# A change to a kernel

A Trainium2 kernel in raw Bass. Each change is traced through the code before it is run; then its result is given, and at the end why.

## The inputs

From the reference program:

~~~python
kernel_name = 'mk_xattn_ffn_d4_seqx_r4_135bb7'
~~~

The reference program's inputs, by name, type and shape:

~~~text
x: float32 [16, 112, 256]
ctx_1024: float32 [16, 375, 256]
mask_BxSxS2_bk1: bool [16, 112, 375]
mask_Bx1xS2_ik0: int32 [16, 1, 375]
L0_xattn_Wk: float32 [256, 256]
L0_xattn_bk: float32 [256]
L0_xattn_Wq: float32 [256, 256]
L0_xattn_bq: float32 [256]
L0_xattn_Wc: float32 [256, 256]
L0_xattn_bc: float32 [256]
L0_ffn_Wr: float32 [256, 8]
L0_ffn_W1: float32 [8, 256, 1024]
L0_ffn_b1: float32 [8, 1024]
L0_ffn_W2: float32 [8, 1024, 256]
L0_ffn_b2: float32 [8, 256]
L1_xattn_Wq: float32 [256, 16, 64]
L1_xattn_Wk: float32 [256, 16, 64]
L1_xattn_Wv: float32 [256, 16, 64]
L1_xattn_Wo: float32 [16, 64, 256]
L1_xattn_proj: float32 [128, 64]
L1_ffn_w1: float32 [8, 256, 128]
L1_ffn_b1: float32 [8, 128]
L1_ffn_w2: float32 [8, 128, 256]
L1_ffn_b2: float32 [8, 256]
L1_ffn_centroids: float32 [8, 256]
L1_ffn_w_route: float32 [8, 256]
L2_xattn_Wq: float32 [256, 1024]
L2_xattn_Wk: float32 [256, 1024]
L2_xattn_Wv: float32 [256, 1024]
L2_xattn_Wo: float32 [1024, 256]
L2_xattn_bo: float32 [256]
L2_ffn_rw1: float32 [256, 256]
L2_ffn_rb1: float32 [256]
L2_ffn_rw2: float32 [256, 8]
L2_ffn_rb2: float32 [8]
L2_ffn_ew1: float32 [8, 256, 512]
L2_ffn_eb1: float32 [8, 512]
L2_ffn_ew2: float32 [8, 512, 256]
L2_ffn_eb2: float32 [8, 256]
L3_xattn_Wq: float32 [256, 256]
L3_xattn_bq: float32 [256]
L3_xattn_Wk: float32 [256, 256]
L3_xattn_bk: float32 [256]
L3_xattn_Wv: float32 [256, 256]
L3_xattn_bv: float32 [256]
L3_xattn_Wo: float32 [256, 256]
L3_xattn_bo: float32 [256]
L3_ffn_Wg: float32 [256, 8]
L3_ffn_bg: float32 [8]
L3_ffn_W1: float32 [8, 256, 256]
L3_ffn_b1: float32 [8, 256]
L3_ffn_W2: float32 [8, 256, 256]
L3_ffn_b2: float32 [8, 256]
~~~

## The kernel

This version passes the check below. Parts that the changes do not touch are left out, as marked.

~~~python
from contextlib import ExitStack
import numpy as np
import concourse.bass as bass
from concourse import mybir
F32 = mybir.dt.float32
F16 = mybir.dt.float16
U32 = mybir.dt.uint32
ALU = mybir.AluOpType
ACT = mybir.ActivationFunctionType
AX = mybir.AxisListType
B, S, D = 16, 112, 256
SK, KT, KP = 375, 3, 125
DC = D // 128
H = 16
# ... lines 15 to 21 left out
HI, LO = 0, 1
PARTS = ((LO, HI), (HI, LO), (HI, HI))
WS = 64.0
BIG = 1e30
class Mem:
# ... lines 27 to 34 left out
    def sb(self, name, shape, dt=F32):
        return self.stack.enter_context(self.nc.sbuf_tensor(f"{self.tag}_{name}", shape, dt))
    def bank(self, name):
        return self.stack.enter_context(self.nc.psum_tensor(f"{self.tag}_{name}", [128, 512], F32))
    def sem(self, name):
        self.sems.append(self.nc.alloc_semaphore(f"{self.tag}_{name}"))
        return self.sems[-1]
def wait_for(eng, sem, value):
    if not isinstance(value, int) or value > 0:
        eng.wait_ge(sem, value)
def chunked(w):
    return w.rearrange("(c p) m -> p c m", p=128)
def load_phase(nc, x, X, ident, iota8, zero, zeroed, cleared, xg):
    with ExitStack() as st:
        m = Mem(nc, st, "load")
        x_in, blank, made = m.sem("x_in"), m.sem("blank"), m.sem("made")
# ... lines 51 to 69 left out
def layernorm_phase(nc, tag, X, XT, ident, xn=None, fetch=None, prepare=None):
    HB = B // 2
    with ExitStack() as st:
# ... lines 73 to 79 left out
        xn = m.sb("xn", [S, B, D]) if xn is None else xn
        banks = [m.bank(f"b{i}") for i in range(8)]
        stats_done, mv_done, std_done, rstd_done = (m.sem(n) for n in ("stats", "mv", "std", "rstd"))
        xn_done, turned, evacuated, eps_done = (m.sem(n) for n in ("xn", "turned", "evac", "eps"))
        with nc.Block() as block:
            if fetch is not None:
# ... lines 86 to 88 left out
            if prepare is not None:
# ... lines 90 to 93 left out
            def _(dve):
# ... lines 95 to 103 left out
                def normalise(i):
                    dve.wait_ge(rstd_done, i + 1)
                    for b in range(i * HB, (i + 1) * HB):
                        dve.tensor_scalar(xn[:, b, :], X[:, b, :], mean_var[:, b, 0:1], rstd[:, b:b + 1],
                                          ALU.subtract, ALU.mult).then_inc(xn_done, 1)
# ... lines 109 to 116 left out
            def _(act):
# ... lines 118 to 123 left out
                for g in range(G):
                    for c in range(DC):
                        act.wait_ge(turned, g * DC + c + 1)
                        act.copy(XT[:, c, g * GW:(g + 1) * GW], banks[g * DC + c][:, 0:GW]).then_inc(evacuated, 1)
# ... lines 128 to 138 left out
def attention_phase(nc, tag, X, XT, ident, ctxT, Wq, Wk, Wo, bo, bq=None, bk=None, Wv=None, bv=None,
# ... lines 140 to 146 left out
    VN = min(VW, 512)
    kv = [("q", c, 0) for c in range(C)] + [("k", c, 0) for c in range(C)]
    if Wv is not None:
        kv += [("v", j, n) for j in range(KT) for n in range(VW // VN)]
# ... lines 151 to 154 left out
    with ExitStack() as st:
# ... lines 156 to 158 left out
        wv = m.sb("wv", [128, DC, VW]) if Wv is not None else None
        wo = m.sb("wo", [128, NB, D])
        bqT = m.sb("bqT", [128, C]) if bq is not None else None
        bkT = m.sb("bkT", [128, C]) if bk is not None else None
        bv_bc = m.sb("bv_bc", [128, VW]) if bv is not None else None
# ... lines 164 to 169 left out
        v = m.sb("v", [KP, 2, KT, VW])
# ... lines 171 to 174 left out
        PT = m.sb("PT", [KP, 2, KT, S])
        yT = m.sb("yT", [128, 2, NB, S])
        if mask is not None:
# ... lines 178 to 180 left out
        weights_in, zeroed, heads_made = m.sem("weights_in"), m.sem("zeroed"), m.sem("heads_made")
        kc_in = [m.sem("kc_in0"), m.sem("kc_in1")]
        v_in = [m.sem("v_in0"), m.sem("v_in1")]
        mask_in = [m.sem("mask_in0"), m.sem("mask_in1")]
        mask_made = m.sem("mask_made")
        projected, evacuated, q_made = m.sem("projected"), m.sem("evacuated"), m.sem("q_made")
        scored, least_done, exp_done, inv_done, P_done = (
            m.sem(n) for n in ("scored", "least", "exp", "inv", "P_done"))
        turned, PT_done, av_done, y_done, out_done, x_done = (
            m.sem(n) for n in ("turned", "PT_done", "av", "y", "out", "x_done"))
        pool_waited, dve_waited, biased = m.sem("pool_waited"), m.sem("dve_waited"), m.sem("biased")
        half = NB // 2
        n_weights = 4 + (Wv is not None) + (bq is not None) + (bk is not None) + (bv is not None)
# ... lines 194 to 201 left out
        first = lambda b: isinstance(b, int) and b == 0
        last = lambda b: isinstance(b, int) and b == B - 1
        def units(h):
            return range(h * per_step, min((h + 1) * per_step, NP)) if h < 12 else ()
        def load(sp, b, u):
            sp.dma_start(kc[:, u, :, :], ctxT[b].rearrange("(c p) s -> p c s", p=128)).then_inc(kc_in[u], 16)
            if ctx is not None:
                if not (isinstance(b, int) and b < 2):
                    sp.wait_ge(av_done, H * (b - 1))
                sp.dma_start(v[:, u, :, :], ctx[b].rearrange("(j p) d -> p j d", p=KP)).then_inc(v_in[u], 16)
            if mask is not None:
                src = mask[b] if mask_kind == "per_query" else mask[b].to_broadcast([S, SK])
                sp.dma_start(mask_raw[:, u, :], src).then_inc(mask_in[u], 16)
        def fetch(sp):
# ... lines 216 to 225 left out
            if Wv is not None:
                sp.dma_start(wv[:, :, :], chunked(Wv)).then_inc(weights_in, 16)
            if bq is not None:
                sp.dma_start(bqT[:, :], bq).then_inc(weights_in, 16)
            if bk is not None:
                sp.dma_start(bkT[:, :], bk).then_inc(weights_in, 16)
            if bv is not None:
# ... lines 233 to 252 left out
        with nc.Block() as block:
            @block.sync
            def _(sp):
                def body(b, u):
                    sp.wait_ge(projected, NP * (b - 1))
                    if mask is not None:
# ... lines 259 to 264 left out
            def _(pool):
                def spread_q(b, u, c):
                    pool.wait_ge(evacuated, NP * b + c + 1)
                    pool.tensor_tensor(q[:, u, c * HC:(c + 1) * HC, :],
                                       q_raw[:, u, c, :].unsqueeze(1).to_broadcast([128, HC, S]),
                                       head_of[:, :].unsqueeze(2).to_broadcast([128, HC, S]),
                                       ALU.mult).then_inc(q_made, 1)
                def scale_P(b, u, h):
                    pool.wait_ge(inv_done, H * b + h + 1)
                    pool.sem_inc(pool_waited, 1)
                    pool.tensor_scalar(P[:, h % 4, :], P[:, h % 4, :], inv[:, u, h:h + 1], 1.0,
                                       ALU.mult, ALU.mult).then_inc(P_done, 1)
                def body(b, u):
                    for h in range(H):
                        if h == 12:
                            pool.tensor_tensor(X[:, b, :], X[:, b, :], bo_bc[:, :], ALU.add).then_inc(biased, 1)
                        for n in units(h):
# ... lines 282 to 295 left out
            def _(act):
                def evacuate(b, u, n):
# ... lines 298 to 300 left out
                    if kind == "q" and hd == 16:
                        if not first(b):
# ... lines 303 to 305 left out
                    elif kind == "q":
                        act.mul(q[0:64, u, 2 * c, :], src[0:64, 0:S], scale)
                        act.mul(q[64:128, u, 2 * c + 1, :], src[64:128, 0:S], scale).then_inc(evacuated, 1)
                    elif kind == "k" and bk is not None:
                        act.activation(k[:, u, c, :], src[:, 0:SK], ACT.Identity,
                                       bias=bkT[:, c:c + 1]).then_inc(evacuated, 1)
                    elif kind == "k":
                        act.copy(k[:, u, c, :], src[:, 0:SK]).then_inc(evacuated, 1)
                    elif bv is None:
                        act.copy(v[:, u, c, w * VN:(w + 1) * VN], src[0:KP, 0:VN]).then_inc(evacuated, 1)
                def exp(b, u, h):
                    act.wait_ge(least_done, H * b + h + 1)
                    if not (first(b) and h < 4):
                        act.wait_ge(turned, H * b + h - 3)
                    src = s_bank[h % 2][0:S, 0:SK] if mask is None else masked[:, h % 2, :]
                    act.activation(P[:, h % 4, :], src, ACT.Exp, bias=least[:, u, h:h + 1], scale=-1.0,
                                   accum_out=total[:, u, h:h + 1]).then_inc(exp_done, 1)
                def take_y(b, u, hf):
                    act.wait_ge(av_done, H * b + 8 * hf + 8)
                    if not (first(b) or (isinstance(b, int) and b == 1)) and hf == 0:
                        act.wait_ge(out_done, b - 1)
                    act.copy(yT[:, u, hf * half:(hf + 1) * half, :],
                             y_bank[hf][:, 0:half * S].rearrange("p (n s) -> p n s", n=half)).then_inc(y_done, 1)
                def body(b, u):
                    for h in range(H):
# ... lines 331 to 334 left out
                        if not last(b):
                            for n in units(h):
                                if not (kv[n][0] == "v" and bv is not None):
                                    evacuate(b + 1, 1 - u, n)
                        if h == 1 and not first(b):
# ... lines 340 to 345 left out
                for n in range(NP):
                    if not (kv[n][0] == "v" and bv is not None):
# ... lines 348 to 353 left out
            def _(dve):
                def make_mask(b, u):
                    dve.wait_ge(mask_in[u], 16 * (b // 2) + 16 if isinstance(b, int) else (b - u) * 8 + 16)
                    if mask_kind == "per_query":
                        dve.tensor_scalar(mask_add[:, u, :], mask_raw[:, u, :], BIG, None, ALU.mult).then_inc(mask_made, 1)
                    else:
                        dve.tensor_scalar(mask_add[:, u, :], mask_raw[:, u, :], 0, BIG, ALU.is_equal,
                                          ALU.mult).then_inc(mask_made, 1)
                def value_bias(b, u, n):
                    _, j, w = kv[n]
                    dve.wait_ge(projected, NP * b + n + 1)
                    dve.tensor_tensor(v[:, u, j, w * VN:(w + 1) * VN], p_bank[n % 2][0:KP, 0:VN],
                                      bv_bc[0:KP, w * VN:(w + 1) * VN], ALU.add).then_inc(evacuated, 1)
                def least_of(b, u, h):
                    dve.wait_ge(scored, H * b + h + 1)
                    if mask is None:
# ... lines 370 to 374 left out
                    if not (first(b) and h < 2):
# ... lines 376 to 382 left out
                def take_PT(b, u, h):
                    dve.wait_ge(turned, H * b + h + 1)
                    if not (first(b) and h < 2):
                        dve.wait_ge(av_done, H * b + h - 1)
                    dve.tensor_copy(PT[:, h % 2, :, :],
                                    t_bank[h % 2][0:KP, 0:KT * S].rearrange("p (j s) -> p j s", j=KT)).then_inc(PT_done, 1)
# ... lines 389 to 392 left out
                def body(b, u):
                    for h in range(H):
                        if mask is not None and h == 2 and not last(b):
# ... lines 396 to 404 left out
                        if not last(b):
                            for n in units(h):
                                if kv[n][0] == "v" and bv is not None:
                                    value_bias(b + 1, 1 - u, n)
                        take_PT(b, u, h)
                        if h == 13 and not first(b):
# ... lines 411 to 413 left out
                if mask is not None:
                    make_mask(0, 0)
                for n in range(NP):
                    if kv[n][0] == "v" and bv is not None:
# ... lines 418 to 426 left out
            def _(pe):
                def project(b, u, n):
                    kind, c, w = kv[n]
                    out = p_bank[n % 2]
                    if n == 0:
                        pe.wait_ge(kc_in[u], 16 * (b // 2) + 16 if isinstance(b, int) else (b - u) * 8 + 16)
                        if not first(b):
                            pe.wait_ge(evacuated, NP * b)
                        if not first(b) and not (isinstance(b, int) and b == 1):
                            pe.wait_ge(x_done, b)
                    elif kind == "v" and bv is not None and kv[n - 1][0] == "k":
# ... lines 438 to 440 left out
                    for i in range(DC):
# ... lines 442 to 447 left out
                        else:
                            mm = pe.matmul(out[0:KP, 0:VN], kc[:, u, i, c * KP:(c + 1) * KP],
                                           wv[:, i, w * VN:(w + 1) * VN], start=i == 0, stop=i == DC - 1)
                    mm.then_inc(projected, 1)
                def score(b, u, h):
# ... lines 453 to 456 left out
                    if not (first(b) and h < 2):
                        pe.wait_ge(exp_done if mask is None else least_done, H * b + h - 1)
                    pe.matmul(s_bank[h % 2][0:S, 0:SK], q[:, u, h, :], k[:, u, h // HC, :],
                              start=True, stop=True).then_inc(scored, 1)
                def turn(b, u, h):
                    pe.wait_ge(P_done, H * b + h + 1)
                    if not (first(b) and h < 2):
                        pe.wait_ge(PT_done, H * b + h - 1)
                    for j in range(KT):
                        mm = pe.transpose(t_bank[h % 2][0:KP, j * S:(j + 1) * S],
                                          P[:, h % 4, j * KP:(j + 1) * KP], ident[0:S, 0:S])
                    mm.then_inc(turned, 1)
                def weigh(b, u, h):
                    pe.wait_ge(PT_done, H * b + h + 1)
                    if h == 0 and ctx is not None:
                        pe.wait_ge(v_in[u], 16 * (b // 2) + 16 if isinstance(b, int) else (b - u) * 8 + 16)
                    if h % 8 == 0 and not first(b):
                        pe.wait_ge(y_done, 2 * b - 1 + h // 8)
                    p0, blk = step * (h % HB), (h % 8) // HB
                    for j in range(KT):
                        mm = pe.matmul(y_bank[h // 8][p0:p0 + hd, blk * S:(blk + 1) * S],
                                       v[:, u, j, h * hd:(h + 1) * hd], PT[:, h % 2, j, :],
                                       start=j == 0, stop=j == KT - 1)
                    mm.then_inc(av_done, 1)
                def out_product(b, u):
                    pe.wait_ge(y_done, 2 * b + 2)
                    if last(b):
                        pe.wait_ge(x_done, 2 + B - 1)
                    else:
                        pe.wait_ge(evacuated, NP * B if isinstance(b, int) and b == B - 2 else NP * (b + 3))
                    for n in range(NB):
                        mm = pe.matmul(p_bank[1][0:S, 0:D], yT[:, u, n, :], wo[:, n, :], start=n == 0, stop=n == NB - 1)
                    mm.then_inc(out_done, 1)
                def body(b, u):
                    for h in range(H):
                        if h < H - 3:
                            score(b, u, h + 3)
                        elif not last(b):
                            score(b + 1, 1 - u, h + 3 - H)
                        todo = list(units(h)) if not last(b) else []
                        if todo:
                            project(b + 1, 1 - u, todo.pop(0))
                        turn(b, u, h)
                        if h > 0:
                            weigh(b, u, h - 1)
                        elif not first(b):
                            weigh(b - 1, 1 - u, H - 1)
                        for n in todo:
                            project(b + 1, 1 - u, n)
                        if h == 13 and not first(b):
                            out_product(b - 1, 1 - u)
                pe.wait_ge(weights_in, 16 * n_weights)
                pe.wait_ge(x_done, 2)
                for n in range(NP):
                    project(0, 0, n)
                for h in range(3):
                    score(0, 0, h)
                bodies(pe, body)
                weigh(B - 1, 1, H - 1)
                out_product(B - 1, 1)
def linear_attention_phase(nc, tag, X, XT, ident, ctxT, WqT, WkT, projT, Wv, Wo):
    DH, M, EPS = 64, 128, 1e-3
    RATIO = 1.0 / float(np.sqrt(M))
    NPAIR = H // 2
    KN = H * M // 512
    VN = H * DH // 512
    VC = DH + 1
    units = [("k", j, n) for j in range(KT) for n in range(KN)] + \
            [("v", j, n) for j in range(KT) for n in range(VN)] + [("q", g, 0) for g in range(H // 4)]
    NU, NK, NV = len(units), KT * KN, KT * VN
    with ExitStack() as st:
        m = Mem(nc, st, tag)
        wkf = m.sb("wkf", [128, 2, DC, H * M], F16)
        wv16 = m.sb("wv16", [128, 2, DC, H * DH], F16)
        wqf = m.sb("wqf", [128, DC, H * M])
        wv = m.sb("wv", [128, DC, H * DH])
        wo = m.sb("wo", [128, NPAIR, D])
        kc = m.sb("kc", [128, 2, DC, SK])
        kc16 = m.sb("kc16", [128, 2, 2, DC, SK], F16)
        kvs = m.sb("kvs", [128, H, VC])
        rden = m.sb("rden", [128, 4 * S])
        attT = m.sb("attT", [128, NPAIR, S])
        fold_in, proj_zero, proj_in, folded, fold_evac = (
# ... lines 540 to 545 stand in the diff
        kvs_done, kvs_evac, nd_done, rden_done, att_done, out_done, x_done = (
            m.sem(n) for n in ("kvs_done", "kvs_evac", "nd", "rden", "att", "out", "x_done"))
        with ExitStack() as st2:
            m2 = Mem(nc, st2, tag + "_fold")
            wT = m2.sb("wT", [128, 2, NPAIR, D])
            pp = m2.sb("pp", [128, 2 * M])
            def fetch(sp):
                sp.dma_start(wT[:, 0, :, :], chunked(WkT)).then_inc(fold_in, 16)
                sp.dma_start(wT[:, 1, :, :], chunked(WqT)).then_inc(fold_in, 16)
                sp.wait_ge(proj_zero, 1)
                sp.dma_start(pp[0:DH, 0:M], projT).then_inc(proj_in, 16)
                sp.dma_start(pp[DH:2 * DH, M:2 * M], projT).then_inc(proj_in, 16)
                sp.dma_start(wv[:, :, :], chunked(Wv)).then_inc(weights_in, 16)
                sp.dma_start(wo[:, :, :], chunked(Wo)).then_inc(weights_in, 16)
                sp.dma_start(kc[:, 0, :, :], ctxT[0].rearrange("(c p) s -> p c s", p=128)).then_inc(kc_in[0], 16)
                sp.dma_start(kc[:, 1, :, :], ctxT[1].rearrange("(c p) s -> p c s", p=128)).then_inc(kc_in[1], 16)
            def prepare(pool):
                pool.memset(pp[:, :], 0.0).then_inc(proj_zero, 1)
            layernorm_phase(nc, tag + "n", X, XT, ident, fetch=fetch, prepare=prepare)
            u_bank = [m.bank(f"u{i}") for i in range(4)]
            kvs_bank = [m.bank("kvs0"), m.bank("kvs1")]
            num_bank, den_bank = m.bank("num"), m.bank("den")
            with nc.Block() as block:
                @block.tensor
                def _(pe):
                    pe.wait_ge(fold_in, 32)
                    pe.wait_ge(proj_in, 32)
                    n = 0
                    for w in range(2):
                        for pr in range(NPAIR):
                            for c in range(DC):
                                if n >= 4:
                                    pe.wait_ge(fold_evac, n - 3)
                                    pe.wait_ge(fold_low, min(n - 3, NPAIR * DC))
                                pe.matmul(u_bank[n % 4][:, 0:2 * M], wT[:, w, pr, c * 128:(c + 1) * 128], pp[:, :],
                                          start=True, stop=True).then_inc(folded, 1)
                                n += 1
                @block.scalar
                def _(act):
                    n = 0
                    for w in range(2):
                        for pr in range(NPAIR):
                            for c in range(DC):
                                act.wait_ge(folded, n + 1)
                                cols = slice(pr * 2 * M, (pr + 1) * 2 * M)
                                act.mul(wkf[:, HI, c, cols] if w == 0 else wqf[:, c, cols], u_bank[n % 4][:, 0:2 * M],
                                        RATIO * WS if w == 0 else RATIO).then_inc(fold_evac, 1)
                                n += 1
                    act.wait_ge(weights_in, 32)
                    act.mul(wv16[:, HI, :, :], wv[:, :, :], WS).then_inc(fold_evac, 1)
                    act.wait_ge(fold_evac, n + 1)
                @block.vector
                def _(dve):
                    n = 0
                    for pr in range(NPAIR):
                        for c in range(DC):
                            dve.wait_ge(fold_evac, n + 1)
                            cols = slice(pr * 2 * M, (pr + 1) * 2 * M)
                            dve.scalar_tensor_tensor(wkf[:, LO, c, cols], u_bank[n % 4][:, 0:2 * M], RATIO * WS,
                                                     wkf[:, HI, c, cols], ALU.mult, ALU.subtract).then_inc(fold_low, 1)
                            n += 1
# ... lines 607 to 614 stand in the diff
            with eng.Fori(0, (B - 2) // 2) as i:
                body(i * 2 + 1, 1)
                body(i * 2 + 2, 0)
            body(B - 1, 1)
        first = lambda b: isinstance(b, int) and b == 0
        last = lambda b: isinstance(b, int) and b == B - 1
        with nc.Block() as block:
            @block.sync
            def _(sp):
                def body(b, u):
                    sp.wait_ge(kc_split, b - 1)
                    sp.dma_start(kc[:, u, :, :], ctxT[b].rearrange("(c p) s -> p c s", p=128)).then_inc(kc_in[u], 16)
                with sp.Fori(1, B // 2) as i:
                    body(i * 2, 0)
# ... lines 629 to 640 stand in the diff
                bodies(pool, body)
            @block.scalar
            def _(act):
                def high(b, u):
                    act.wait_ge(kc_in[u], 16 * (b // 2) + 16 if isinstance(b, int) else (b - u) * 8 + 16)
                    if not (isinstance(b, int) and b < 2):
                        act.wait_ge(unit_done, NU * (b - 2) + NK + NV)
                    act.copy(kc16[:, u, HI, :, :], kc[:, u, :, :]).then_inc(kc_hi, 1)
# ... lines 649 to 658 stand in the diff
                        act.wait_ge(kvs_done, 4 * b + g + 1)
                        act.copy(kvs[:, 4 * g:4 * g + 4, :],
                                 kvs_bank[g % 2][:, 0:4 * VC].rearrange("p (h d) -> p h d", d=VC)).then_inc(kvs_evac, 1)
                high(0, 0)
                bodies(act, body)
# ... lines 664 to 669 stand in the diff
                def divide(b, u, hf):
                    dve.wait_ge(nd_done, 2 * b + hf + 1)
                    if not (first(b) and hf == 0):
                        dve.wait_ge(att_done, 2 * b + hf)
                    dve.reciprocal(rden[:, :], den_bank[:, 0:4 * S]).then_inc(rden_done, 1)
                    dve.wait_ge(rden_done, 2 * b + hf + 1)
                    dve.tensor_tensor(attT[:, 4 * hf:4 * hf + 4, :], num_bank[:, 0:4 * S].rearrange("p (n s) -> p n s", s=S),
                                      rden[:, :].rearrange("p (n s) -> p n s", s=S), ALU.mult).then_inc(att_done, 1)
                def add_out(b):
                    dve.wait_ge(out_done, b + 1)
                    dve.tensor_tensor(X[:, b, :], num_bank[0:S, 0:D], X[:, b, :], ALU.add).then_inc(x_done, 1)
                def body(b, u):
                    for n in range(NK):
# ... lines 683 to 692 stand in the diff
                bodies(dve, body)
                divide(B - 1, 1, 0)
                divide(B - 1, 1, 1)
                add_out(B - 1)
                dve.wait_ge(x_done, B)
            @block.tensor
            def _(pe):
                def evacuated(b, n):
                    if n < 0:
                        b, n = b - 1, n + NU
                    kind = units[n][0]
# ... lines 704 to 710 stand in the diff
                    kind, j, w = units[n]
                    if n == 0:
                        pe.wait_ge(kc_split, b + 1)
                    if not (first(b) and n < 4):
                        evacuated(b, n - 4)
                    out = u_bank[(u * NU + n) % 4]
                    if kind == "q":
                        for hh in range(4):
                            h = 4 * j + hh
                            for c in range(DC):
                                mm = pe.matmul(out[:, hh * S:(hh + 1) * S], wqf[:, c, h * M:(h + 1) * M],
                                               XT[:, c, bass.ds(b * S, S)], start=c == 0, stop=c == DC - 1)
                    else:
                        wt = wkf if kind == "k" else wv16
                        n_mm = 0
                        for a, z in PARTS:
                            for c in range(DC):
                                mm = pe.matmul(out[0:KP, 0:512], kc16[:, u, a, c, j * KP:(j + 1) * KP],
                                               wt[:, z, c, w * 512:(w + 1) * 512], start=n_mm == 0,
                                               stop=n_mm == len(PARTS) * DC - 1)
# ... lines 731 to 738 stand in the diff
                        elif not first(b):
# ... lines 740 to 748 stand in the diff
                    pe.wait_ge(q_evac, 4 * b + 2 * hf + 2)
                    if not first(b) or hf == 1:
                        pe.wait_ge(att_done, 2 * b + hf)
                    if hf == 0 and not first(b):
                        pe.wait_ge(x_done, b)
                    for pr in range(4):
                        for which in range(2):
                            for side in range(2):
                                h = 8 * hf + 2 * pr + side
                                lhs = kvs[:, h, 0:DH] if which == 0 else kvs[:, h, DH:VC].to_broadcast([128, DH])
                                mm = pe.matmul((num_bank, den_bank)[which][side * DH:(side + 1) * DH, pr * S:(pr + 1) * S],
                                               lhs, qp[:, u, h, :], start=True, stop=True)
                    mm.then_inc(nd_done, 1)
                def out_product(b):
                    pe.wait_ge(att_done, 2 * b + 2)
                    for n in range(NPAIR):
                        mm = pe.matmul(num_bank[0:S, 0:D], attT[:, n, :], wo[:, n, :], start=n == 0, stop=n == NPAIR - 1)
                    mm.then_inc(out_done, 1)
                def body(b, u):
                    for n in range(NK):
                        if n == NK // 2 and not first(b):
                            num_den(b - 1, 1 - u, 0)
                        unit(b, u, n)
                    if not first(b):
                        num_den(b - 1, 1 - u, 1)
                    for n in range(NK, NK + NV):
                        unit(b, u, n)
                    if not first(b):
                        out_product(b - 1)
                    for n in range(NK + NV, NU):
                        unit(b, u, n)
                    sum_keys(b, u)
# ... lines 781 to 787 stand in the diff
                out_product(B - 1)
def router_phase(nc, tag, X, XT, gates, ident, iota8, kind, b2, Wr=None, bias=None, cent=None,
                 rw1=None, rb1=None, hots=None, weights=None, xn=None, add_xn=False):
    LW = 2 * E if kind == "cos" else E
    with ExitStack() as st:
        m = Mem(nc, st, tag)
        wr = m.sb("wr", [128, DC, LW])
        b2s = m.sb("b2s", [E, D])
        logits = m.sb("logits", [S, B, E])
        best = m.sb("best", [S, B, 8])
        where = m.sb("where", [S, B, 8], U32)
        wheref = m.sb("wheref", [S, B, 8])
        hot = m.sb("hot", [S, B, E])
        hot1 = m.sb("hot1", [S, B, E]) if hots is None else hots[0]
        hot2 = m.sb("hot2", [S, B, E]) if hots is None or kind != "two" else hots[1]
        ex = m.sb("ex", [S, B, E])
        total = m.sb("total", [S, B])
        gT = m.sb("gT", [E, B, S])
        weights_in, added, logits_done, link, exp_done, sub_done, gates_done = (
            m.sem(n) for n in ("weights_in", "added", "logits", "link", "exp", "sub", "gates"))
        gt_turned, gt_evac, out_done, x_done = (m.sem(n) for n in ("gt", "gt_evac", "out", "x_done"))
        c_sq, c_norm, c_scaled, c_turned, c_in, x_sq, x_norm = (
            m.sem(n) for n in ("c_sq", "c_norm", "c_scaled", "c_turned", "c_in", "x_sq", "x_norm"))
        hid, hid_evac = m.sem("hid"), m.sem("hid_evac")
        n_in = 2
        if bias is not None:
            bias_bc = m.sb("bias_bc", [S, E])
            n_in += 1
        if kind == "cos":
            cn = m.sb("cn", [E, D])
            cjunk = m.sb("cjunk", [E, D])
            cstat = m.sb("cstat", [E, 3])
            xjunk = m.sb("xjunk", [S, 2, D])
            xstat = m.sb("xstat", [S, 3, B])
            both = m.sb("both", [S, B, LW])
            n_in += 1
        if kind == "two":
            w1 = m.sb("w1", [128, DC, D])
            b1 = m.sb("b1", [128, DC])
            hidden = m.sb("hidden", [128, DC, B * S])
            n_in += 2
        def fetch(sp):
            sp.dma_start(b2s[:, :], b2).then_inc(weights_in, 16)
            sp.dma_start(wr[:, :, LW - E:LW], chunked(Wr)).then_inc(weights_in, 16)
            if bias is not None:
                sp.dma_start(bias_bc[:, :], bias.unsqueeze(0).to_broadcast([S, E])).then_inc(weights_in, 16)
            if kind == "cos":
                sp.dma_start(cn[:, :], cent).then_inc(weights_in, 16)
            if kind == "two":
                sp.dma_start(w1[:, :, :], chunked(rw1)).then_inc(weights_in, 16)
                sp.dma_start(b1[:, :], rb1).then_inc(weights_in, 16)
        layernorm_phase(nc, tag + "n", X, XT, ident, xn=xn, fetch=fetch)
        bank = m.bank("logits_ps")
        gt_bank = [m.bank(f"gt{i}") for i in range(4)]
        ob = [m.bank(f"ob{i}") for i in range(2)]
        extra = m.bank("extra")
        with nc.Block() as block:
            if add_xn:
                @block.gpsimd
                def _(pool):
                    for t in range(B):
                        pool.tensor_tensor(X[:, t, :], X[:, t, :], xn[:, t, :], ALU.add).then_inc(added, 1)
            @block.tensor
            def _(pe):
                pe.wait_ge(weights_in, 16 * n_in)
                if kind == "cos":
                    pe.wait_ge(c_scaled, 1)
                    for c in range(DC):
                        mm = pe.transpose(extra[:, c * E:(c + 1) * E], cn[:, c * 128:(c + 1) * 128], ident[0:E, 0:E])
                    mm.then_inc(c_turned, 1)
                    pe.wait_ge(c_in, 1)
                    for t in range(B):
                        if t >= 2:
                            pe.wait_ge(x_sq, t - 1)
                        for c in range(DC):
                            mm = pe.transpose(ob[t % 2][0:S, c * 128:(c + 1) * 128], XT[:, c, t * S:(t + 1) * S], ident[:, :])
                        mm.then_inc(out_done, 1)
                src = XT
                if kind == "two":
                    src = hidden
# ... lines 868 to 897 left out
            def _(act):
                if kind == "cos":
# ... lines 900 to 902 left out
                    act.copy(wr[:, :, 0:E], extra[:, 0:DC * E].rearrange("p (c e) -> p c e", e=E)).then_inc(c_in, 1)
# ... lines 904 to 919 left out
                for g in range(G):
                    act.wait_ge(gt_turned, g + 1)
                    act.copy(gT[:, g * GT:(g + 1) * GT, :],
                             gt_bank[g][0:E, 0:GW].rearrange("p (t s) -> p t s", t=GT)).then_inc(gt_evac, 1)
            @block.vector
            def _(dve):
# ... lines 926 to 933 left out
                if kind == "cos":
                    dve.tensor_tensor_reduce(cjunk[:, :], cn[:, :], cn[:, :], 1.0, 0.0, ALU.mult, ALU.add,
# ... lines 936 to 939 left out
                    dve.tensor_scalar(cn[:, :], cn[:, :], cstat[:, 2:3], None, ALU.mult).then_inc(c_scaled, 1)
# ... lines 941 to 944 left out
                if kind == "cos":
                    step(dve.tensor_copy(both[:, :, :], bank[0:S, 0:B * LW].rearrange("s (b l) -> s b l", l=LW)))
                    step(dve.tensor_tensor(logits[:, :, :], both[:, :, 0:E], wide(xstat[:, 2, :].unsqueeze(2)), ALU.mult))
                    step(dve.tensor_tensor(logits[:, :, :], logits[:, :, :], both[:, :, E:LW], ALU.add))
                elif bias is not None:
# ... lines 950 to 973 left out
                else:
                    dve.tensor_tensor(ex[:, :, :], logits[:, :, :], wide(best[:, :, 0:1]), ALU.subtract).then_inc(sub_done, 1)
                    dve.wait_ge(exp_done, 1)
                    if kind != "prob":
                        step(dve.tensor_tensor(ex[:, :, :], ex[:, :, :], hot[:, :, :], ALU.mult))
                    step(dve.tensor_reduce(total[:, :], ex[:, :, :], AX.X, ALU.add))
                    step(dve.reciprocal(total[:, :], total[:, :]))
                    dve.tensor_tensor(out, (hot if kind == "prob" else ex)[:, :, :], wide(total[:, :].unsqueeze(2)),
                                      ALU.mult).then_inc(gates_done, 1)
                if weights is not None:
                    dve.wait_ge(gates_done, 1)
                    for n, w in enumerate(weights):
                        step(dve.tensor_tensor(ex[:, :, :], out, (hot1, hot2)[n][:, :, :], ALU.mult))
# ... lines 987 to 994 left out
def ffn_phase(nc, tag, X, XT, gates, W1, b1, W2, F, func):
# ... lines 996 to 998 left out
    with ExitStack() as st:
# ... lines 1000 to 1006 left out
        w_in = [m.sem("w_in0"), m.sem("w_in1")]
        h_done, h_evac, o_done, x_done = (m.sem(n) for n in ("h_done", "h_evac", "o_done", "x_done"))
# ... lines 1009 to 1013 left out
        with nc.Block() as block:
# ... lines 1015 to 1087 left out
            def _(dve):
                def body(i):
                    for s in range(SG):
                        u, g = divmod(s, G)
                        for t in range(GT):
# ... lines 1093 to 1096 left out
                            dve.scalar_tensor_tensor(out=X[:, b, :], in0=o_bank[t][0:S, 0:D],
                                                     scalar=gates[:, :, :].rearrange("s e b -> s (e b)")[:, bass.ds((i * 2 + u) * B + b, 1)],
                                                     in1=X[:, b, :], op0=ALU.mult, op1=ALU.add).then_inc(x_done, 1)
                turns(dve, body)
                dve.wait_ge(x_done, E * B)
def dispatch_phase(nc, tag, xn, hots, slots, tile_expert, xg, cleared, TS):
    K = len(hots)
    JMAX = B * S // TS
    with ExitStack() as st:
        m = Mem(nc, st, tag)
        before = m.sb("before", [S, S])
# ... lines 1108 to 1123 left out
        made, tri, hot_done, counted, link, slots_done, sent = (
            m.sem(n) for n in ("made", "tri", "hot_done", "counted", "link", "slots_done", "sent"))
        with nc.Block() as block:
# ... lines 1127 to 1154 left out
            def _(dve):
# ... lines 1156 to 1176 left out
                step(dve.tensor_scalar(start_row[:, :], start[:, 0:E], float(TS), None, ALU.mult))
# ... lines 1178 to 1181 left out
                for k in range(K):
                    step(dve.tensor_tensor(picked[:, :, :], row[:, :, :], hots[k][:, :, :], ALU.mult))
# ... lines 1184 to 1191 left out
def experts_phase(nc, tag, xg, yg, tile_expert, ident, W1, b1, W2, F, func, TS):
    FC, MT, R = F // 128, TS // 128, 3
    TURNS = NT // R
    with ExitStack() as st:
# ... lines 1196 to 1206 left out
        w1_in = [m.sem(f"w1_in{i}") for i in range(R)]
        w2_in = [m.sem(f"w2_in{i}") for i in range(R)]
        xs_in = [m.sem(f"xs_in{i}") for i in range(R)]
        stored = [m.sem(f"stored{i}") for i in range(R)]
        turned, xT_done, h_done, h_evac, o_done, y_done = (
            m.sem(n) for n in ("turned", "xT", "h_done", "h_evac", "o_done", "y"))
# ... lines 1213 to 1317 left out
def combine_phase(nc, tag, X, yg, slots, weights):
    K = len(slots)
    with ExitStack() as st:
        m = Mem(nc, st, tag)
        got = m.sb("got", [S, K * B, D])
        fetched = [m.sem(f"fetched{i}") for i in range(8)]
        x_done = m.sem("x_done")
        with nc.Block() as block:
# ... lines 1326 to 1335 left out
            def _(dve):
                for n in range(K * B):
# ... lines 1338 to 1341 left out
                    dve.scalar_tensor_tensor(out=X[:, b, :], in0=got[:, n, :], scalar=weights[k][:, b:b + 1],
                                             in1=X[:, b, :], op0=ALU.mult, op1=ALU.add).then_inc(x_done, 1)
                dve.wait_ge(x_done, K * B)
def store_phase(nc, out, X, cleared):
    with ExitStack() as st:
        m = Mem(nc, st, "store")
        stored = m.sem("stored")
# ... lines 1349 to 1354 left out
def build(nc, a, out, stop=8):
    with ExitStack() as st:
# ... lines 1357 to 1364 left out
        zero, zeroed, cleared = m.sb("zero", [128, ZR * D]), m.sem("zeroed"), m.sem("cleared")
# ... lines 1366 to 1447 left out
~~~

## The check

Each version is built for the chip and then run in the instruction-level simulator with its race detector on. The run must end, and the outputs must be finite and agree with the reference within bounds. A version can fail by a data race, a semaphore race, a deadlock, NaN or inf, wrong values, a read of memory that it has not written, or a refusal by the build. The simulator fills memory that was never written with NaN and refuses most reads of bytes that still belong to an earlier tile. The race detector takes semaphore waits and drains, with what follows from them, as order. Queue order serves between TensorE's matmuls and transposes, except in the row-tile case below; on another engine it does not order a compute instruction's write after an earlier compute instruction's read, whatever the distance. It also counts as data races, when nothing orders them, two engines on one PSUM bank and 32-partition quadrant, reads included; two matmuls from different row tiles of one tiling mode into one bank and quadrant; and two Pool instructions in which different Q7 cores both read or both write the same 16 partitions, the cores being counted from each operand's start partition. A wait on an engine's compute instruction covers its earlier compute instructions. Most reads of SBUF or PSUM bytes last written under another tensor's name are refused, padding included.

## Change 1, to the kernel above

~~~diff
--- before.py
+++ after.py
@@ -540,6 +540,7 @@
             m.sem(n) for n in ("fold_in", "proj_zero", "proj_in", "folded", "fold_evac"))
         weights_in, fold_low, wv_split = m.sem("weights_in"), m.sem("fold_low"), m.sem("wv_split")
         kc_hi, kc_split = m.sem("kc_hi"), m.sem("kc_split")
+        k_hi, k_low, v_low = m.sem("k_hi"), m.sem("k_low"), m.sem("v_low")
         kc_in = [m.sem("kc_in0"), m.sem("kc_in1")]
         ones_made, unit_done, k_evac, v_evac, q_evac = (
             m.sem(n) for n in ("ones", "unit", "k_evac", "v_evac", "q_evac"))
@@ -607,8 +608,9 @@
                     dve.wait_ge(fold_evac, 2 * n + 1)
                     dve.scalar_tensor_tensor(wv16[:, LO, :, :], wv[:, :, :], WS, wv16[:, HI, :, :], ALU.mult,
                                              ALU.subtract).then_inc(wv_split, 1)
-        kp = m.sb("kp", [KP, KT, H * M])
-        v = m.sb("v", [KP, 2, KT, H, VC])
+        kp = m.sb("kp", [KP, 4, 512])
+        kp16 = m.sb("kp16", [KP, 2, KT, H * M], F16)
+        v16 = m.sb("v16", [KP, 2, KT, H, VC], F16)
         qp = m.sb("qp", [128, 2, H, S])
         def bodies(eng, body):
             body(0, 0)
@@ -629,12 +631,21 @@
                     body(i * 2 + 1, 1)
             @block.gpsimd
             def _(pool):
-                pool.memset(v[:, :, :, :, DH:VC], 1.0).then_inc(ones_made, 1)
+                pool.memset(v16[:, HI, :, :, DH:VC], 1.0).then_inc(ones_made, 1)
+                pool.memset(v16[:, LO, :, :, DH:VC], 0.0).then_inc(ones_made, 1)
                 def low(b, u):
                     pool.wait_ge(kc_hi, b + 1)
                     pool.tensor_tensor(kc16[:, u, LO, :, :], kc[:, u, :, :], kc16[:, u, HI, :, :],
                                        ALU.subtract).then_inc(kc_split, 1)
+                def feature_low(b, u, n):
+                    _, j, w = units[n]
+                    pool.wait_ge(k_hi, NK * b + n + 1)
+                    pool.tensor_tensor(kp16[:, LO, j, w * 512:(w + 1) * 512], kp[:, n % 4, :],
+                                       kp16[:, HI, j, w * 512:(w + 1) * 512],
+                                       ALU.subtract).then_inc(k_low, 1)
                 def body(b, u):
+                    for n in range(NK):
+                        feature_low(b, u, n)
                     if not last(b):
                         low(b + 1, 1 - u)
                 low(0, 0)
@@ -649,10 +660,16 @@
                 def body(b, u):
                     if not last(b):
                         high(b + 1, 1 - u)
+                    for n in range(NK):
+                        _, j, w = units[n]
+                        act.wait_ge(k_evac, NK * b + n + 1)
+                        if n == 0 and not first(b):
+                            act.wait_ge(kvs_done, 4 * b)
+                        act.copy(kp16[:, HI, j, w * 512:(w + 1) * 512], kp[:, n % 4, :]).then_inc(k_hi, 1)
                     for n in range(NK, NK + NV):
                         _, j, w = units[n]
                         act.wait_ge(unit_done, NU * b + n + 1)
-                        act.mul(v[:, u, j, w * 8:(w + 1) * 8, 0:DH],
+                        act.mul(v16[:, HI, j, w * 8:(w + 1) * 8, 0:DH],
                                 u_bank[(u * NU + n) % 4][0:KP, 0:512].rearrange("p (h d) -> p h d", d=DH),
                                 1.0 / WS).then_inc(v_evac, 1)
                     for g in range(H // 4):
@@ -664,6 +681,8 @@
             @block.vector
             def _(dve):
                 def take(b, u, n, dst, rows, cols, sem, ws=1.0):
+                    if sem is k_evac and not (first(b) and n < 4):
+                        dve.wait_ge(k_low, NK * b + n - 3)
                     dve.wait_ge(unit_done, NU * b + n + 1)
                     dve.tensor_scalar(dst, u_bank[(u * NU + n) % 4][0:rows, 0:cols], 0.0, EPS * ws, ALU.max,
                                       ALU.add).then_inc(sem, 1)
@@ -683,10 +702,17 @@
                         _, j, w = units[n]
                         if n == NK // 2 and not first(b):
                             divide(b - 1, 1 - u, 0)
-                        take(b, u, n, kp[:, j, w * 512:(w + 1) * 512], KP, 512, k_evac, WS)
+                        take(b, u, n, kp[:, n % 4, :], KP, 512, k_evac, WS)
                     if not first(b):
                         divide(b - 1, 1 - u, 1)
                         add_out(b - 1)
+                    for n in range(NK, NK + NV):
+                        _, j, w = units[n]
+                        dve.wait_ge(v_evac, NV * b + n - NK + 1)
+                        dve.scalar_tensor_tensor(v16[:, LO, j, w * 8:(w + 1) * 8, 0:DH],
+                                                 u_bank[(u * NU + n) % 4][0:KP, 0:512].rearrange("p (h d) -> p h d", d=DH),
+                                                 1.0 / WS, v16[:, HI, j, w * 8:(w + 1) * 8, 0:DH], ALU.mult,
+                                                 ALU.subtract).then_inc(v_low, 1)
                     for g in range(H // 4):
                         take(b, u, NK + NV + g, qp[:, u, 4 * g:4 * g + 4, :].rearrange("p n s -> p (n s)"),
                              128, 4 * S, q_evac)
@@ -704,7 +730,7 @@
                     if kind == "k":
                         pe.wait_ge(k_evac, NK * b + n + 1)
                     elif kind == "v":
-                        pe.wait_ge(v_evac, NV * b + n - NK + 1)
+                        pe.wait_ge(v_low, NV * b + n - NK + 1)
                     else:
                         pe.wait_ge(q_evac, (H // 4) * b + n - NK - NV + 1)
                 def unit(b, u, n):
@@ -731,8 +757,8 @@
                                 n_mm += 1
                     mm.then_inc(unit_done, 1)
                 def sum_keys(b, u):
-                    pe.wait_ge(k_evac, NK * (b + 1))
-                    pe.wait_ge(v_evac, NV * (b + 1))
+                    pe.wait_ge(k_low, NK * (b + 1))
+                    pe.wait_ge(v_low, NV * (b + 1))
                     for g in range(H // 4):
                         if g >= 2:
                             pe.wait_ge(kvs_evac, 4 * b + g - 1)
@@ -740,9 +766,13 @@
                             pe.wait_ge(kvs_evac, 4 * b + g - 1)
                         for hh in range(4):
                             h = 4 * g + hh
-                            for j in range(KT):
-                                mm = pe.matmul(kvs_bank[g % 2][:, hh * VC:(hh + 1) * VC], kp[:, j, h * M:(h + 1) * M],
-                                               v[:, u, j, h, :], start=j == 0, stop=j == KT - 1)
+                            n_mm = 0
+                            for a, z in PARTS:
+                                for j in range(KT):
+                                    mm = pe.matmul(kvs_bank[g % 2][:, hh * VC:(hh + 1) * VC],
+                                                   kp16[:, a, j, h * M:(h + 1) * M], v16[:, z, j, h, :],
+                                                   start=n_mm == 0, stop=n_mm == len(PARTS) * KT - 1)
+                                    n_mm += 1
                         mm.then_inc(kvs_done, 1)
                 def num_den(b, u, hf):
                     pe.wait_ge(kvs_evac, 4 * b + 2 * hf + 2)
@@ -781,7 +811,7 @@
                 pe.wait_ge(weights_in, 32)
                 pe.wait_ge(wv_split, 1)
                 pe.wait_ge(fold_low, NPAIR * DC)
-                pe.wait_ge(ones_made, 1)
+                pe.wait_ge(ones_made, 2)
                 bodies(pe, body)
                 num_den(B - 1, 1, 0)
                 num_den(B - 1, 1, 1)
~~~

### Trace

**1. The diff in order.**
- Semaphores `k_hi`, `k_low`, `v_low` are added.
- `kp` shrinks to `[KP, 4, 512]` F32, a four-slot ring. `kp16 [KP, 2, KT, H*M]` and `v16 [KP, 2, KT, H, VC]` are new F16 tensors. `v` is gone, and so is its `u` index.
- Pool: there are two memsets of the last column of `v16` (HI 1.0, LO 0.0), each adding to `ones_made`. `feature_low` writes `kp16[LO]` and increments `k_low`.
- ACT: copies `kp` into `kp16[HI]` (`k_hi`); the v evacuation now writes `v16[HI]`.
- DVE: `take` waits on `k_low` for k units. The k takes write `kp[:, n % 4, :]`. A new loop after `add_out(b - 1)` writes `v16[LO]` and increments `v_low`.
- PE: `evacuated` for a v unit waits on `v_low`. `sum_keys` waits on `k_low` and `v_low` and runs nine matmuls per head. The start waits for `ones_made` 2.

**2. Constants.** `KN = 16*128//512 = 4` and `VN = 16*64//512 = 2`. So NK = 12, NV = 6, and there are 4 q units: NU = 22. Units 0..11 are k, 12..17 are v, 18..21 are q.

**3. Space.** Per partition, the old `kp` + `v` took 24576 + 24960 = 49536 bytes. The new three take 8192 + 24576 + 12480 = 45248 bytes. The phase shrinks, so nothing runs out.

**4. Operands.** Pool's `feature_low` reads only SBUF (`kp`, `kp16`) and writes SBUF, so the ban on GpSimd touching PSUM is kept. The DVE `scalar_tensor_tensor` has one PSUM input (`u_bank`) and one SBUF input, within the single PSUM tensor input that the Trainium skill's PSUM page allows VectorE. The matmul takes two F16 operands of 125 partitions, `[125,128]` and `[125,65]`, into F32 PSUM at columns `hh*65` up to 260, inside one bank.

**5. Does the `kp` ring hold?** Take unit 4 of b=0: `dve.wait_ge(k_low, 12*0 + 4 - 3)` = 1, so Pool has read slot 0. Pool had waited for `k_hi` 1, so ACT has read it too. For b=1, n=0: `k_low >= 9`, which is unit 8 of b=0, slot 0. 12 is a multiple of 4, so the slots line up. ACT reads after `k_evac >= 12b+n+1`. The ring is ordered.

**6. Single-buffered `kp16` and `v16`: can b+1 overwrite what PE still reads for b?** ACT at n == 0 does `act.wait_ge(kvs_done, 4 * b)`, meaning all four groups of b-1 are complete. The ACT writes of `v16[HI]` come later behind that blocking wait. Pool's LO writes follow `k_hi` and DVE's LO writes follow `v_evac`, both behind the same wait. PE's `sum_keys` waits `k_low >= 12(b+1)` and `v_low >= 6(b+1)`, which also cover the HI writes. Ordered in both directions.

**7. Column DH of `v16`.** Pool writes HI and LO once, and PE waits for `ones_made` 2. The other writers use `0:DH`, so they touch other bytes. Every element read is written under the name `v16`.

**8. Values.** kp = hi + lo and v = hi + lo, and PARTS sums lo·hi, hi·lo and hi·hi. DVE forms `u*(1/64) - HI`, and ACT used the same `1/WS`, a power of two. The factor WS on kp cancels between numerator and denominator. No algebraic fault.

**9. PSUM bank sharing on v units.** ACT reads `u_bank` slot n, then DVE reads it after `v_evac`. PE rewrites it at unit n+4 after `v_low`. No two engines meet on the bank.

**10. First body, b = 0.** PE issues units 0..3 freely. Unit 4 waits `k_evac` 1, and so on. The k takes need `k_low`, which needs Pool, which needs ACT's `k_hi`. ACT first does `high(1, 1)`, which needs only `kc_in[1]`. Pool has done `low(0, 0)`. For v, units 12..15 wait for `k_evac` 9..12. Unit 16 waits `v_low` 1: DVE, with `first(b)`, skips divide and add_out, waits `v_evac` 1, which ACT gives once `unit_done` is 13 and its twelve copies are through. That flows. The q units 18..21 wait `v_low` 3..6, all delivered. `sum_keys(0, 0)` finishes, and `kvs_done` = 4.

**11. Second body, b = 1: where does `v_low` come from?** DVE's order is: twelve takes with `divide(0, 0, 0)` before unit 6; `divide(0, 0, 1)`; `add_out(0)`; then the `v_low` loop. `add_out(0)` opens with `dve.wait_ge(out_done, b + 1)`, here 1. So no `v_low` increment of b=1 (values 7..12) can occur before `out_done` reaches 1.

**12. When does PE give `out_done` 1?** PE's body is:
`for n in range(NK, NK + NV): unit(b, u, n)`, then
`if not first(b): out_product(b - 1)`.
`out_product(0)` is therefore issued after units 12..17 of b=1. In `unit`, `evacuated(b, n - 4)` runs first:
- units 12, 13, 14, 15 wait for units 8..11, which are k, so `k_evac` 21..24. DVE has done these before its divides.
- unit 16 waits for unit 12: `pe.wait_ge(v_low, 6*1 + 12 - 12 + 1)` = 7.

`v_low` stands at 6 from b=0. PE blocks in unit 16 until DVE passes `add_out(0)`, and DVE blocks in `add_out(0)` until PE passes unit 17.

**13. Is there another source that breaks the cycle?** `v_low` is incremented only in the DVE loop. `out_done` is incremented only in `out_product`, with the PE queue behind unit 16. Before the change unit 16 waited for `v_evac` 7, from ACT, which does not wait for `out_done`, so the same order of calls flowed. The divides before it are satisfiable: `num_den(0, 0, 1)` precedes the v units and waits `att_done` 1, given by `divide(0, 0, 0)`. So both engines do arrive at the cycle. The semaphores count the same on every schedule, and no timing avoids it.

**14. The others at that point.** ACT gives `v_evac` for units 12..15 of b=1, then waits `unit_done` 22+17 = 39 for unit 16. Pool finishes its features and `low(2, 0)`, then waits for b=2's `k_hi`. All engines stop.

**15. Weighing.** Hazards on `kp`, `kp16`, `v16` and the banks are closed by `k_low`, `kvs_done` and `v_evac`/`v_low`. The only fault found is the cycle of step 12: PE unit 16 on `v_low` 7, DVE on `out_done` 1. It is certain, and is met in the first body after b=0. `build`'s call of this phase stands in lines left out. The forecast is a hang.

Verdict before the run: it deadlocks (chance of passing: 3 in 100).

### Result

The version deadlocked.

~~~text
DeadlockException: Deadlock detected!
simulate(): machine quiescent with 19 timeline(s) still parked — deadlock:
  Core 0: PE waits for DVE, DVE waits for PE.
  The program has branches, so an instruction said to be still to come may never run.
  Core 0: PE is stuck at I-6127 (Matmult, kernel.py:754): a2_v_low (Sem114) is 6 and must be >= 7. DVE I-5332 (TensorScalarPtr, kernel.py:712) would add 1, but comes 3 instructions after I-17779, where DVE is stuck; 17 more instructions would add to it.
  Core 0: DV
~~~

## Trying a fix

Steps 11 and 12 found it: PE's I-6127 in unit 16 needs `a2_v_low` 7 and sees 6. DVE's I-5332 would add 1, three instructions after I-17779, by count the `out_done` wait in `add_out(0)`. The `v_low` loop must precede that wait.

~~~diff
--- before.py
+++ after.py
@@ -704,7 +704,4 @@
                             divide(b - 1, 1 - u, 0)
                         take(b, u, n, kp[:, n % 4, :], KP, 512, k_evac, WS)
-                    if not first(b):
-                        divide(b - 1, 1 - u, 1)
-                        add_out(b - 1)
                     for n in range(NK, NK + NV):
                         _, j, w = units[n]
@@ -714,4 +711,7 @@
                                                  1.0 / WS, v16[:, HI, j, w * 8:(w + 1) * 8, 0:DH], ALU.mult,
                                                  ALU.subtract).then_inc(v_low, 1)
+                    if not first(b):
+                        divide(b - 1, 1 - u, 1)
+                        add_out(b - 1)
                     for g in range(H // 4):
                         take(b, u, NK + NV + g, qp[:, u, 4 * g:4 * g + 4, :].rearrange("p n s -> p (n s)"),
~~~

DVE now gives `v_low` 7 to 12 before `divide(0, 0, 1)`. PE reaches the v units without that divide, since `num_den(0, 0, 1)` needs only `att_done` 1; then `out_product(0)` gets `att_done` 2 and `add_out(0)` gets `out_done` 1. Counts, space and the order of divides, `add_out` and q takes stay. The remaining risk is a fault in F16 range or accuracy, or in a left-out line, which the hang hid; it seems small. Chance of passing: 90 in 100.

The patched version passed the check.

The run confirms that the reordered body ends, race-free in the simulator and within bounds; it was not run on a chip. The patch cures the fault and keeps the change. Moving `divide(b - 1, 1 - u, 1)` as well is not needed to break the cycle: it waits for `nd_done`, which PE gives in `num_den` before its v units. "needs only `att_done` 1" is false: `num_den(0, 0, 1)` also waits for `kvs_evac` 4 and `q_evac` 4, both from the b=0 bodies. Untested: `out_product(b - 1)` before PE's v units.

## Why change 1 failed

The deciding rule is the code's: each engine meets its waits in stream order, and nothing else increments either semaphore. An increment that PE waits for can never come if it is placed behind a wait on work that PE issues only after its own wait. Before the change ACT's `v_evac` alone released the v banks, and ACT's stream has no wait on `out_done`, so `add_out(b - 1)` before DVE's q takes closed no cycle. A chip would hang too (not run); the Trainium skill's page on debugging hangs lists unsatisfiable semaphore waits as a cause.

The trace in hindsight. The forecast was right, with the real cause, decided by steps 11 to 13. One detail in step 12 is false: of `k_evac` 21..24 it says "DVE has done these before its divides". Those are units 8..11, and `divide(b - 1, 1 - u, 0)` stands at `n == NK // 2`, unit 6. They come after the first divide and before the second, and the cycle is unaffected. The patched version's pass with the same ring and single-buffered tensors supports steps 5, 6 and 9 in the simulator.

To carry over. When a release, of a PSUM bank or of any other buffer, moves to another engine, find the new increment in that engine's stream. Check that no earlier wait there needs, directly or through other engines, work that the waiting engine issues only after its wait for that increment.
